# Recommendation scoring: attention-weighted history pooling, then a Dice network

A Trainium2 kernel in Tile, and a series of changes to it. Each change is traced through the code, then its result is given.

The kernel scores 16,384 users in 32 blocks of 512, and each block is cut into 69 chunks; all 2,208 chunks are handled as 1,104 pairs. For a pair, `fetch` gathers embedding rows on GpSimd and transposes them on TensorE. `hidden` forms the attention layer in PSUM, `attend_rows`, `spread` and `attend_tail` turn it into weights, and `pool` sums the weighted rows into `pooled`, while five tail fields go to `pres`. `top1`, `top2` and `top3` then run the final network, per block and, for the last block, per quarter of 128 columns. The dictionary `plan` places nearly every piece of work at a step, `tc.manual_schedule()` issues the steps in that order, and tile slots and tracked reads and writes order the engines.

## The inputs

The reference program's inputs, by name, type and shape:

~~~text
r_batch_user: int32 [16384, 69]
r_batch_label: int32 [16384, 1]
L0_rec_emb: float32 [100001, 96]
L0_rec_W1: float32 [384, 64]
L0_rec_b1: float32 [64]
L0_rec_a1: float32 [64]
L0_rec_W2: float32 [64, 16]
L0_rec_b2: float32 [16]
L0_rec_W3: float32 [16, 1]
L0_rec_b3: float32 [1]
L0_rec_Wf1: float32 [1056, 200]
L0_rec_bf1: float32 [200]
L0_rec_af1: float32 [200]
L0_rec_Wf2: float32 [200, 80]
L0_rec_bf2: float32 [80]
L0_rec_af2: float32 [80]
L0_rec_Wf3: float32 [80, 1]
L0_rec_bf3: float32 [1]
L0_rec_window: float32 [10, 69]
~~~

## The kernel

This version passes the check below.

~~~python
from contextlib import ExitStack
import numpy as np
import concourse.bass as bass
import concourse.tile as tile
from concourse import mybir
from concourse._compat import with_exitstack
from concourse.masks import make_identity
F32 = mybir.dt.float32
I32 = mybir.dt.int32
AF = mybir.ActivationFunctionType
ALU = mybir.AluOpType
PSUM = bass.MemoryType.PSUM
P = 128
B, F, E, G = 16384, 69, 96, 10
ITEM_NUM = 100000
H1, H2 = 64, 16
D1, D2 = 200, 80
DH = D1 // 2
BLK = 512
NBLK = B // BLK
FM = 64
NTAIL = F - FM
NS = BLK // FM
NMAIN = BLK // NS
NCH = NMAIN + NTAIL
NQ = BLK // P
NT = NCH * 4
NCOL = NT + NQ
NPAIR = NBLK * NCH // 2
S_DICE = float(1.0 / np.sqrt(1.0 + 1e-9))
S_BN = float(1.0 / np.sqrt(1.0 + 1e-5))
POOL_LAG = 8
CLOSE = 8
class Pack:
    def __init__(self, **shapes):
        self.places, self.width = {}, 0
        for name, (row, n, m) in shapes.items():
            self.places[name] = slice(row, row + n), slice(self.width, self.width + m)
            self.width += m
    def of(self, tile, name):
        p, c = self.places[name]
        return tile[p, c]
    def fill(self, **values):
        t = np.zeros((P, self.width), np.float32)
        for name, v in values.items():
            p, c = self.places[name]
            t[p, c] = v
        return t
NEAR = Pack(
    W1=(0, E, 4 * H1),
    b1=(E, 1, H1),
    a1=(0, P, 1),
    W2T=(0, H2, 2 * H1),
    W3=(0, H2, 1),
    b2=(0, H2, 1),
    b3=(0, P, 1),
    wtile=(0, P, 2 * G),
)
FAR = Pack(
    wrow=(0, E, NTAIL * G),
    Wf1=(0, E, (G + 1) * D1),
    Wf2=(0, DH, 2 * D2),
    Wf3=(0, D2, 1),
    bf1=(0, DH, 2),
    af1=(0, DH, 2),
    bf2=(0, D2, 1),
    af2=(0, D2, 1),
    bf3=(0, P, 1),
)
@with_exitstack
def rec_kernel(
    ctx: ExitStack,
    tc: tile.TileContext,
    idx: bass.AP,
    emb: bass.AP,
    rows: bass.AP,
    near: bass.AP,
    far: bass.AP,
    out: bass.AP,
):
    nc = tc.nc
    const = ctx.enter_context(tc.tile_pool(name="const", bufs=1))
    ipool = ctx.enter_context(tc.tile_pool(name="ipool", bufs=2))
    upool = ctx.enter_context(tc.tile_pool(name="upool", bufs=14))
    tpool = ctx.enter_context(tc.tile_pool(name="tpool", bufs=4))
    ypool = ctx.enter_context(tc.tile_pool(name="ypool", bufs=6))
    rpool = ctx.enter_context(tc.tile_pool(name="rpool", bufs=2))
    bpool = ctx.enter_context(tc.tile_pool(name="bpool", bufs=2))
    xpool = ctx.enter_context(tc.tile_pool(name="xpool", bufs=1))
    def by_field(ap):
        return ap.rearrange("e (s o) -> e s o", o=1).to_broadcast([ap.shape[0], NS, FM])
    def load_ids(n):
        t = ipool.tile([P, NCOL], I32, tag="ids", name=f"ids{n}")
        nc.sync.dma_start(out=t, in_=idx[n])
        return t
    ids = {0: load_ids(0)}
    wn = const.tile([P, NEAR.width], F32, name="wn")
    nc.sync.dma_start(out=wn, in_=near)
    wf = const.tile([P, FAR.width], F32, name="wf")
    nc.scalar.dma_start(out=wf, in_=far)
    ident = const.tile([P, P], F32, name="ident")
    make_identity(nc, ident)
    w1 = NEAR.of(wn, "W1").rearrange("e (k h) -> e k h", h=H1)
    Cq = const.tile([E + 1, H1], F32, name="Cq")
    nc.vector.tensor_add(Cq[0:E, :], w1[:, 0, :], w1[:, 2, :])
    nc.vector.tensor_copy(Cq[E : E + 1], NEAR.of(wn, "b1"))
    Wp = w1[:, 3, :]
    As = [const.tile([P, NMAIN // 4, H1], F32, name=f"A{i}") for i in range(2)]
    nc.vector.tensor_sub(As[0][0:E, 0, :], w1[:, 1, :], w1[:, 2, :])
    nc.vector.tensor_copy(As[0][0:E, 1:, :], As[0][0:E, 0:1, :].to_broadcast([E, NMAIN // 4 - 1, H1]))
    nc.vector.tensor_copy(As[1][0:E], As[0][0:E])
    A = As[0][0:E, 0, :]
    uTs = [[const.tile([P, 512], F32, name=f"uT{v}_{i}") for i in range(3)] for v in range(4)]
    def ones():
        for i in range(3):
            for v in range(4):
                nc.vector.tensor_copy(
                    uTs[v][i][E:P, :].rearrange("e (s f) -> e s f", f=FM),
                    by_field(ident[E:P, E + v * NS : E + (v + 1) * NS]),
                )
    qTs = []
    for i in range(2):
        t = const.tile([E + 1, BLK], F32, name=f"qT{i}")
        nc.vector.memset(t[E : E + 1, :], 1.0)
        qTs.append(t)
    a1c = NEAR.of(wn, "a1")
    na1c = const.tile([P, 1], F32, name="na1c")
    nc.vector.tensor_scalar(na1c, a1c, -1.0, 1.0, ALU.mult, ALU.add)
    w3 = NEAR.of(wn, "W3")
    w3b = const.tile([H2, E], F32, name="w3b")
    nc.vector.tensor_copy(w3b, w3.to_broadcast([H2, E]))
    b2m = const.tile([H2, P], F32, name="b2m")
    nc.vector.tensor_copy(b2m, NEAR.of(wn, "b2").to_broadcast([H2, P]))
    v2 = const.tile([P, 32], F32, name="v2")
    nc.vector.memset(v2, 0.0)
    vrep = const.tile([P, E], F32, name="vrep")
    bb = const.tile([P, 1], F32, name="bb")
    R = NEAR.of(wn, "wtile")
    wr = FAR.of(wf, "wrow").rearrange("e (f g) -> e f g", g=G)
    wf1 = FAR.of(wf, "Wf1").rearrange("e (k n) -> e k n", n=D1)
    wf2 = FAR.of(wf, "Wf2").rearrange("e (k n) -> e k n", n=D2)
    wf3 = FAR.of(wf, "Wf3")
    bf1c = [FAR.of(wf, "bf1")[:, i : i + 1] for i in range(2)]
    af1c = [FAR.of(wf, "af1")[:, i : i + 1] for i in range(2)]
    bf2c = FAR.of(wf, "bf2")
    af2c = FAR.of(wf, "af2")
    bf3c = FAR.of(wf, "bf3")
    res = const.tile([P, NBLK * NQ], F32, name="res")
    def dice_weights(b, a, name):
        sb, sa, sna = (const.tile(list(b.shape), F32, name=f"{name}_{k}") for k in range(3))
        nc.vector.tensor_scalar_mul(sb, b, S_BN * S_DICE)
        nc.vector.tensor_scalar_mul(sa, a, S_BN)
        nc.vector.tensor_scalar(sna, a, -S_BN, S_BN, ALU.mult, ALU.add)
        return sb, sa, sna
    dice1 = [dice_weights(b, a, f"dice1_{i}") for i, (b, a) in enumerate(zip(bf1c, af1c))]
    dice2 = dice_weights(bf2c, af2c, "dice2")
    with tc.tile_pool(name="prep_ps", bufs=1, space=PSUM) as pps:
        pv = pps.tile([P, E], F32, name="pv")
        nc.tensor.matmul(pv, NEAR.of(wn, "W2T"), w3b, start=True, stop=True)
        nc.vector.tensor_copy(vrep, pv)
        for i in range(2):
            nc.vector.tensor_copy(v2[i * H1 : (i + 1) * H1, i : i + 1], pv[i * H1 : (i + 1) * H1, 0:1])
        pb = pps.tile([P, 1], F32, name="pb")
        nc.tensor.matmul(pb, b2m, w3, start=True, stop=True)
        nc.vector.tensor_add(bb, pb, NEAR.of(wn, "b3"))
    ps_tr = ctx.enter_context(tc.tile_pool(name="ps_tr", bufs=2, space=PSUM))
    ps_h = ctx.enter_context(tc.tile_pool(name="ps_h", bufs=2, space=PSUM))
    ps_x = ctx.enter_context(tc.tile_pool(name="ps_x", bufs=2, space=PSUM))
    ps_acc = ctx.enter_context(tc.tile_pool(name="ps_acc", bufs=1, space=PSUM))
    ps_m = ctx.enter_context(tc.tile_pool(name="ps_m", bufs=1, space=PSUM))
    V = const.tile([E, NTAIL, D1], F32, name="V")
    def tail_weights(f):
        nc.vector.tensor_scalar_mul(V[:, f, :], wf1[:, 0, :], wr[:, f, 0:1])
        for g in range(1, G):
            nc.vector.scalar_tensor_tensor(
                V[:, f, :], wf1[:, g, :], wr[:, f, g : g + 1], V[:, f, :], ALU.mult, ALU.add
            )
    def gather(table, dst, index):
        nc.gpsimd.indirect_dma_start(
            out=dst,
            out_offset=None,
            in_=table,
            in_offset=bass.IndirectOffsetOnAxis(ap=index, axis=0),
        )
    def chunk(c):
        n, k = divmod(c, NCH)
        if n == NBLK - 1:
            k = (k - NTAIL) % NCH
        return n, k
    def head_gather(n):
        q = bpool.tile([P, NQ, E], F32, tag="q", name=f"q{n}")
        for k in range(NQ):
            gather(emb, q[:, k, :], ids[n][:, NT + k : NT + k + 1])
        return q
    def head_turn(n, q):
        pq = ps_x.tile([E, BLK], F32, tag="x", name=f"pq{n}")
        for k in range(NQ):
            nc.tensor.transpose(pq[:, k * P : (k + 1) * P], q[:, k, :], ident)
        nc.vector.tensor_copy(qTs[n % 2][0:E, 0:BLK], pq)
    def head_rows(n):
        for h in range(2):
            pc = ps_x.tile([P, NMAIN // 8, H1], F32, tag="x", name=f"pc{n}_{h}")
            for k in range(NMAIN // 8):
                x = (h * NMAIN // 8 + k) * 4 * NS
                nc.tensor.matmul(pc[E:P, k, :], qTs[n % 2][:, x : x + 4 * NS], Cq, start=True, stop=True)
            nc.scalar.copy(As[n % 2][E:P, h * NMAIN // 8 : (h + 1) * NMAIN // 8, :], pc[E:P])
    turns = [0] * 4
    def room(k):
        v = k % 4 if k < NMAIN else turns.index(min(turns))
        turns[v] += 1
        return uTs[v][turns[v] % len(uTs[v])]
    def fetch(i, between=None):
        u = upool.tile([P, 8, E], F32, tag="u", name=f"u{i}")
        uT = []
        quT = tpool.tile([E, 2, 512], F32, tag="quT", name=f"quT{i}")
        for j in range(2):
            if j == 1 and between:
                between()
            n, k = chunk(2 * i + j)
            ptr = ps_tr.tile([E, 512], F32, tag="tr", name=f"ptr{i}_{j}")
            for t in range(4):
                gather(rows, u[:, 4 * j + t, :], ids[n][:, 4 * k + t : 4 * k + t + 1])
                nc.tensor.transpose(ptr[:, t * P : (t + 1) * P], u[:, 4 * j + t, :], ident)
            q = qTs[n % 2][0:E]
            if k < NMAIN:
                nc.vector.tensor_tensor(
                    quT[:, j, :].rearrange("e (s f) -> e s f", f=FM),
                    ptr.rearrange("e (s f) -> e s f", f=FM),
                    by_field(q[:, k * NS : (k + 1) * NS]),
                    ALU.mult,
                )
            else:
                nc.vector.tensor_tensor(quT[:, j, :], ptr, q[:, 0:BLK], ALU.mult)
            uT.append(room(k))
            nc.scalar.copy(uT[j][0:E], ptr)
        return u, uT, quT
    def hidden(i, uT, quT):
        ph = ps_h.tile([P, 512], F32, tag="h", name=f"ph{i}")
        places = [chunk(2 * i + j) for j in range(2)]
        sums = [ph[j * H1 : (j + 1) * H1, :] for j in range(2)]
        for (n, k), p in zip(places, sums):
            if k >= NMAIN:
                nc.tensor.matmul(p, Cq, qTs[n % 2], start=True, stop=False)
        for j, ((n, k), p) in enumerate(zip(places, sums)):
            if k < NMAIN:
                nc.tensor.matmul(p, As[n % 2][:, k // 4, :], uT[j], start=True, stop=False)
            else:
                nc.tensor.matmul(p, A, uT[j][0:E], start=False, stop=False)
        for j, p in enumerate(sums):
            nc.tensor.matmul(p, Wp, quT[:, j, :], start=False, stop=True)
        y = ypool.tile([P, 512], F32, tag="y", name=f"y{i}")
        nc.scalar.activation(y, ph, AF.Sigmoid, scale=S_DICE)
        nc.scalar.activation(y, y, AF.Identity, bias=a1c, scale=na1c)
        nc.vector.tensor_mul(y, ph, y)
        return y
    def attend_rows(b, n):
        pr = ps_x.tile([P, 512], F32, tag="x", name=f"prow{b}")[0 : 32 * n]
        for k in range(n):
            nc.tensor.matmul(pr[32 * k : 32 * (k + 1), :], v2, ys[b + k], start=True, stop=True)
        row = rpool.tile([P, 512], F32, tag="row", name=f"row{b}")[0 : 32 * n]
        nc.scalar.copy(row, pr)
        bands[b] = row
    def attend_tail(i, j, y, uT):
        n, k = chunk(2 * i + j)
        pa = ps_x.tile([E, 512], F32, tag="x", name=f"pa{i}_{j}")
        nc.tensor.matmul(pa, vrep[j * H1 : (j + 1) * H1, :], y[j * H1 : (j + 1) * H1, :], start=True, stop=True)
        nc.vector.scalar_tensor_tensor(pres[n][:, k - NMAIN, :], pa, bb[0:E], uT[j][0:E], ALU.add, ALU.mult)
    def spread(b, n):
        row = bands.pop(b)
        pt = ps_x.tile([P, 4, n, 32], F32, tag="x", name=f"patt{b}")
        for t in range(4):
            nc.tensor.transpose(
                pt[:, t].rearrange("p k j -> p (k j)"), row[:, t * P : (t + 1) * P], ident[0 : 32 * n, 0 : 32 * n]
            )
        rw = rpool.tile([P, 16, 2, 2 * G], F32, tag="rw", name=f"rw{b}")[:, 0 : 4 * n]
        for j in range(2):
            nc.vector.scalar_tensor_tensor(
                rw[:, :, j, :],
                pt.rearrange("p t k j -> p (t k) j")[:, :, j : j + 1].to_broadcast([P, 4 * n, 2 * G]),
                bb,
                R.rearrange("p (o g) -> p o g", o=1).to_broadcast([P, 4 * n, 2 * G]),
                ALU.add,
                ALU.mult,
            )
        for k in range(n):
            rws[b + k] = rw[:, k::n]
            ys.pop(b + k)
    def pool(i):
        u, rw = us.pop(i), rws.pop(i)
        todo = [(j, *chunk(2 * i + j)) for j in range(2)]
        todo = [(j, n, k) for j, n, k in todo if k < NMAIN]
        if not todo:
            return
        pa = ps_acc.tile([E, 2, NS, G], F32, tag="acc", name=f"acc{i}")
        for j, n, k in todo:
            for t in range(4):
                nc.tensor.matmul(
                    pa[:, j, 2 * t : 2 * t + 2, :].rearrange("e n g -> e (n g)"),
                    u[:, 4 * j + t, :],
                    rw[:, t, j, :],
                    start=True,
                    stop=True,
                )
        if len(todo) == 2:
            _, n, k = todo[0]
            nc.vector.tensor_copy(
                pooled[n][:, :, k * NS : (k + 2) * NS].rearrange("e g s -> e s g"),
                pa.rearrange("e j s g -> e (j s) g"),
            )
        else:
            j, n, k = todo[0]
            nc.vector.tensor_copy(
                pooled[n][:, :, k * NS : (k + 1) * NS].rearrange("e g s -> e s g"), pa[:, j]
            )
    def dice(x, g, p, b, weights):
        sb, sa, sna = weights
        nc.scalar.activation(g, p, AF.Sigmoid, bias=sb, scale=S_BN * S_DICE)
        nc.scalar.activation(g, g, AF.Identity, bias=sa, scale=sna)
        nc.vector.scalar_tensor_tensor(x, p, b, g, ALU.add, ALU.mult)
    KTOP = G + 1 + NTAIL
    def top1(n, cols, h, part, p1):
        if part == 0:
            p1 = ps_m.tile([DH, BLK], F32, tag="m", name=f"p1_{n}_{h}_{cols.start}")[:, cols]
        for k in range(part * KTOP // 4, (part + 1) * KTOP // 4):
            if k < NTAIL:
                w, x = V[:, k], pres[n][:, k, cols]
            elif k == NTAIL:
                w, x = wf1[:, G], qTs[n % 2][0:E, cols]
            else:
                w, x = wf1[:, k - NTAIL - 1], pooled[n][:, k - NTAIL - 1, cols]
            nc.tensor.matmul(p1, w[:, h * DH : (h + 1) * DH], x, start=(k == 0), stop=(k == KTOP - 1))
        if part < 3:
            return p1
        g1 = xpool.tile([DH, BLK], F32, tag="g1", name=f"g1_{n}_{h}_{cols.start}")[:, cols]
        dice(x1s[n][:, h, cols], g1, p1, bf1c[h], dice1[h])
    def top2(n, cols):
        x2 = xpool.tile([D2, BLK], F32, tag="x2", name=f"x2_{n}_{cols.start}")[:, cols]
        g2 = xpool.tile([DH, BLK], F32, tag="g1", name=f"g2_{n}_{cols.start}")[0:D2, cols]
        p2 = ps_m.tile([D2, BLK], F32, tag="m", name=f"p2_{n}_{cols.start}")[:, cols]
        for i in range(2):
            nc.tensor.matmul(p2, wf2[:, i, :], x1s[n][:, i, cols], start=(i == 0), stop=(i == 1))
        dice(x2, g2, p2, bf2c, dice2)
        return x2
    def top3(n, cols, x2):
        k0, k1 = cols.start // P, cols.stop // P
        p3 = ps_m.tile([P, k1 - k0], F32, tag="m", name=f"p3_{n}_{cols.start}")
        for k in range(k1 - k0):
            nc.tensor.matmul(p3[:, k : k + 1], x2[:, k * P : (k + 1) * P], wf3, start=True, stop=True)
        nc.vector.tensor_scalar(res[:, n * NQ + k0 : n * NQ + k1], p3, bf3c, None, ALU.add)
    def store(n):
        p4 = ps_x.tile([n, P], F32, tag="x", name="p4")
        nc.tensor.transpose(p4, res[:, 0:n], ident)
        r = ypool.tile([P, 512], F32, tag="y", name="r")[0:n, 0:P]
        nc.vector.tensor_copy(r, p4)
        nc.sync.dma_start(out=out[0 : n * P].rearrange("(m p) o -> m (p o)", p=P), in_=r)
    def top3_last(x2):
        p3 = ps_m.tile([1, P], F32, tag="m", name="p3_last")
        nc.tensor.matmul(p3, wf3, x2, start=True, stop=True)
        r = ypool.tile([P, 512], F32, tag="y", name="r1")[0:1, 0:P]
        nc.vector.tensor_scalar(r, p3, bf3c[0:1], None, ALU.add)
        nc.sync.dma_start(out=out[B - P :].rearrange("p o -> o p"), in_=r)
    pooled, pres, x1s, x2s, qs, us, hs, ys, bands, rws, p1s = ({} for _ in range(11))
    def top_steps(n, cols):
        def half(h, part):
            if n not in x1s:
                x1s[n] = xpool.tile([DH, 2, BLK], F32, tag="x1", name=f"x1_{n}")
            p1s[n] = top1(n, cols, h, part, p1s.get(n))
        steps = [lambda h=h, part=part: half(h, part) for h in range(2) for part in range(4)]
        steps.append(lambda: x2s.__setitem__(n, top2(n, cols)))
        if n * BLK + cols.stop < B:
            steps.append(lambda: top3(n, cols, x2s.pop(n)))
        else:
            steps.append(lambda: top3_last(x2s.pop(n)))
        return steps
    def rows_of(b, n):
        return lambda: attend_rows(b, n)
    def spread_of(b, n):
        return lambda: spread(b, n)
    def pool_of(k):
        return lambda: pool(k)
    def hidden_of(k):
        return lambda: ys.__setitem__(k, hidden(k, *hs[k]))
    def tails_of(k):
        def work():
            uT = hs.pop(k)[0]
            for j in range(2):
                if chunk(2 * k + j)[1] >= NMAIN:
                    attend_tail(k, j, ys[k], uT)
        return work
    def fetch_of(k, between=()):
        def work():
            for j in range(2):
                n = chunk(2 * k + j)[0]
                if n not in pooled:
                    pooled[n] = bpool.tile([E, G, BLK], F32, tag="pooled", name=f"pooled{n}")
                    pres[n] = xpool.tile([E, NTAIL, BLK], F32, tag=f"pre{n == NBLK - 1}", name=f"pre{n}")
            u, uT, quT = fetch(k, lambda: [w() for w in between])
            us[k], hs[k] = u, (uT, quT)
        return work
    plan = {}
    def at(step, *work):
        plan.setdefault(step, []).extend(work)
    close = NPAIR - CLOSE
    for i in range(close):
        if i >= POOL_LAG:
            at(i, pool_of(i - POOL_LAG))
        if i >= 3 and (i - 3) % 4 == 3:
            at(i, rows_of(i - 6, 4))
        if i >= 3:
            at(i, tails_of(i - 3))
        if i >= 4 and (i - 4) % 4 == 3:
            at(i, spread_of(i - 7, 4))
        if i >= 2:
            at(i, hidden_of(i - 2))
        at(i, fetch_of(i))
    c = close
    at(c, pool_of(c - 8), pool_of(c - 7), tails_of(c - 3), hidden_of(c - 2), fetch_of(c))
    at(c + 1, pool_of(c - 6), pool_of(c - 5), tails_of(c - 2), hidden_of(c - 1), fetch_of(c + 1))
    at(c + 2, rows_of(c - 4, 4), tails_of(c - 1), hidden_of(c), spread_of(c - 4, 4), pool_of(c - 4), fetch_of(c + 2))
    at(c + 3, pool_of(c - 3), pool_of(c - 2), hidden_of(c + 1), fetch_of(c + 3, [hidden_of(c + 2)]))
    at(c + 4, pool_of(c - 1), fetch_of(c + 4, [hidden_of(c + 3)]))
    at(c + 5, rows_of(c, 4), spread_of(c, 4), pool_of(c), fetch_of(c + 5, [hidden_of(c + 4)]))
    at(c + 6, pool_of(c + 1), pool_of(c + 2), fetch_of(c + 6, [hidden_of(c + 5)]))
    at(c + 7, pool_of(c + 3), rows_of(c + 4, 2), fetch_of(c + 7, [spread_of(c + 4, 2), hidden_of(c + 6)]))
    for n in range(NBLK):
        first, end = n * NCH // 2, ((n + 1) * NCH - 1) // 2
        if n > 0:
            at(first - 20, lambda n=n: ids.__setitem__(n, load_ids(n)))
            at(first - 14, lambda n=n: qs.__setitem__(n, head_gather(n)))
            at(first - 11, lambda n=n: head_turn(n, qs.pop(n)))
            at(first - 9, lambda n=n: head_rows(n))
        if n < NBLK - 1:
            for s, work in enumerate(top_steps(n, slice(0, BLK))):
                at(end + POOL_LAG + 4 + s, work)
    for f in range(NTAIL):
        at(2 + 2 * f, lambda f=f: tail_weights(f))
    quarter = [top_steps(NBLK - 1, slice(r * P, (r + 1) * P)) for r in range(NQ)]
    for s in range(10):
        at(c - 4 + s // 3, quarter[0][s])
        at(c + s // 3, quarter[1][s])
    d = NPAIR
    at(d, pool_of(c + 4), hidden_of(c + 7), pool_of(c + 5), *quarter[2][0:4], rows_of(c + 6, 2), *quarter[2][4:8])
    at(d, quarter[2][8], spread_of(c + 6, 2), quarter[2][9], quarter[3][0])
    at(d, pool_of(c + 6), pool_of(c + 7), lambda: store(B // P - 1), *quarter[3][1:])
    with tc.manual_schedule():
        qs[0] = head_gather(0)
        head_turn(0, qs.pop(0))
        head_rows(0)
        ones()
        for i in range(NPAIR + 1):
            for work in plan.pop(i, []):
                work()
    assert not plan
def kernel(**inputs):
    import concourse.bacc as bacc
    from concourse.bass_utils import run_bass_kernel_spmd
    x = {k.removeprefix("L0_rec_").removeprefix("r_"): np.asarray(v) for k, v in inputs.items()}
    user = x["batch_user"].reshape(NBLK, BLK, F)
    main = user[:, :, :FM].reshape(NBLK, NMAIN * 4, P).transpose(0, 2, 1)
    tail = user[:, :, FM:].reshape(NBLK, NQ, P, NTAIL).transpose(0, 2, 3, 1).reshape(NBLK, P, NTAIL * NQ)
    labels = x["batch_label"].reshape(NBLK, NQ, P).transpose(0, 2, 1)
    window = x["window"]
    wtile = np.zeros((2, FM, 2, G), np.float32)
    for n in range(2):
        wtile[n, :, n, :] = window[:, :FM].T
    ids = np.concatenate([main, tail, labels], axis=2)
    def side_by_side(a, n):
        return a.reshape(n, -1, a.shape[1]).transpose(1, 0, 2).reshape(-1, n * a.shape[1])
    arrays = {
        "idx": ids,
        "emb": x["emb"],
        "rows": np.concatenate([x["emb"][:ITEM_NUM], np.zeros((1, E), np.float32)], axis=0),
        "near": NEAR.fill(
            W1=side_by_side(x["W1"], 4),
            b1=x["b1"],
            a1=np.tile(x["a1"], 2)[:, None],
            W2T=np.tile(x["W2"].T, 2),
            W3=x["W3"],
            b2=x["b2"][:, None],
            b3=x["b3"],
            wtile=wtile.reshape(P, 2 * G),
        ),
        "far": FAR.fill(
            wrow=window[:, FM:].T.reshape(-1),
            Wf1=side_by_side(x["Wf1"], G + 1),
            Wf2=side_by_side(x["Wf2"], 2),
            Wf3=x["Wf3"],
            bf1=x["bf1"].reshape(2, DH).T,
            af1=x["af1"].reshape(2, DH).T,
            bf2=x["bf2"][:, None],
            af2=x["af2"][:, None],
            bf3=x["bf3"],
        ),
    }
    arrays = {f"in_{k}": np.ascontiguousarray(v) for k, v in arrays.items()}
    nc = bacc.Bacc("TRN2", target_bir_lowering=False, num_devices=1)
    args = [
        nc.dram_tensor(k, v.shape, mybir.dt.from_np(v.dtype), kind="ExternalInput").ap() for k, v in arrays.items()
    ]
    out = nc.dram_tensor("out_0", (B, 1), F32, kind="ExternalOutput").ap()
    with tile.TileContext(nc) as tc:
        rec_kernel(tc, *args, out)
    r = run_bass_kernel_spmd(nc, [arrays], core_ids=[0])
    return r.results[0]["out_0"]
~~~

## The check

Each version is built for the chip and then run in the instruction-level simulator with its race detector on. The run must end, and the outputs must be finite and agree with the reference within bounds. A version can fail by a data race (a PSUM bank conflict among them), a semaphore race, a deadlock, NaN or inf, wrong values, a read of memory that it has not written, or a refusal by the build. The simulator fills memory that was never written with NaN and refuses most reads of bytes that still belong to an earlier tile. Tile gives a tile its slot at its first write; tiles of one tag take their slots in the order in which the code first writes them, while other ready work may be reordered; a deadlock over slots is found when the kernel is built.

## Change 1, to the kernel above

~~~diff
--- before.py
+++ after.py
@@ -82,8 +82,9 @@
     const = ctx.enter_context(tc.tile_pool(name="const", bufs=1))
     ipool = ctx.enter_context(tc.tile_pool(name="ipool", bufs=2))
     upool = ctx.enter_context(tc.tile_pool(name="upool", bufs=14))
-    tpool = ctx.enter_context(tc.tile_pool(name="tpool", bufs=4))
-    ypool = ctx.enter_context(tc.tile_pool(name="ypool", bufs=6))
+    tpool = ctx.enter_context(tc.tile_pool(name="tpool", bufs=5))
+    hpool = ctx.enter_context(tc.tile_pool(name="hpool", bufs=3))
+    ypool = ctx.enter_context(tc.tile_pool(name="ypool", bufs=8))
     rpool = ctx.enter_context(tc.tile_pool(name="rpool", bufs=2))
     bpool = ctx.enter_context(tc.tile_pool(name="bpool", bufs=2))
     xpool = ctx.enter_context(tc.tile_pool(name="xpool", bufs=1))
@@ -350,13 +351,13 @@
     def store(n):
         p4 = ps_x.tile([n, P], F32, tag="x", name="p4")
         nc.tensor.transpose(p4, res[:, 0:n], ident)
-        r = ypool.tile([P, 512], F32, tag="y", name="r")[0:n, 0:P]
+        r = xpool.tile([n, P], F32, tag="r", name="r")
         nc.vector.tensor_copy(r, p4)
         nc.sync.dma_start(out=out[0 : n * P].rearrange("(m p) o -> m (p o)", p=P), in_=r)
     def top3_last(x2):
         p3 = ps_m.tile([1, P], F32, tag="m", name="p3_last")
         nc.tensor.matmul(p3, wf3, x2, start=True, stop=True)
-        r = ypool.tile([P, 512], F32, tag="y", name="r1")[0:1, 0:P]
+        r = xpool.tile([1, P], F32, tag="r1", name="r1")
         nc.vector.tensor_scalar(r, p3, bf3c[0:1], None, ALU.add)
         nc.sync.dma_start(out=out[B - P :].rearrange("p o -> o p"), in_=r)
     pooled, pres, x1s, x2s, qs, us, hs, ys, bands, rws, p1s = ({} for _ in range(11))
@@ -440,8 +441,10 @@
         at(c + s // 3, quarter[1][s])
     d = NPAIR
     at(d, pool_of(c + 4), hidden_of(c + 7), pool_of(c + 5), *quarter[2][0:4], rows_of(c + 6, 2), *quarter[2][4:8])
-    at(d, quarter[2][8], spread_of(c + 6, 2), quarter[2][9], quarter[3][0])
-    at(d, pool_of(c + 6), pool_of(c + 7), lambda: store(B // P - 1), *quarter[3][1:])
+    at(d, spread_of(c + 6, 2), quarter[2][8], *quarter[3][0:1])
+    at(d, pool_of(c + 6), pool_of(c + 7))
+    at(d, quarter[2][9], lambda: store(B // P - 1))
+    at(d, *quarter[3][1:])
     with tc.manual_schedule():
         qs[0] = head_gather(0)
         head_turn(0, qs.pop(0))
~~~

The change deepens `tpool` and `ypool`, opens a pool `hpool`, gives `r` and `r1` tags of their own in `xpool`, and regroups the steps at `d`. Two things are to be checked: whether all SBUF pools together fit in a partition, and whether the one `ps_m` slot of tag `"m"` is free when `top3` first writes its `p3` after `quarter[3][0]`.

Per partition, `const` takes 55,488 bytes: twelve `uT` tiles 24,576, `wf` 9,696, `As` 8,192, `qTs` 4,096, `V` 4,000, `wn` 1,888 and small tiles 3,040. `ipool` takes 2 × 1,120, `upool` 14 × 3,072, `tpool` 5 × 4,096, `ypool` 8 × 2,048, `rpool` 2 × 4,608, `bpool` 2 × 22,016, and `hpool` has no tile: 190,848 in all. `xpool` asks for two `pre` tags of 10,240, `x1` 4,096, `g1` and `x2` 2,048 each, `r` and `r1` 512 each: 29,696. The Trainium skill's SBUF page leaves 224 − 16 = 208 KiB, 212,992 bytes. The sum is 220,544, so `xpool` finds no room.

`quarter[3][0]` opens a `p1` in the one `"m"` slot with k = 0 to 3. Its other twelve matmuls and its `dice` stand in `*quarter[3][1:]`, behind `quarter[2][9]`, whose `p3` needs that slot. This second fault is a deadlock, but scheduling happens on leaving `TileContext`. Pool space is settled inside `rec_kernel`, so the refusal over `xpool` comes first.

Verdict: the build refuses it.

Result: the version was refused by the build.

~~~text
ValueError: Not enough space for pool "xpool" with 29 kb per partition, max_allocated=0 in MemoryType.SB. There was 21.46875 kb per partition left
  Pool allocated at kernel.py:90
  line 505, in kernel: rec_kernel(tc, *args, out)
~~~

## Change 2, to the kernel above

~~~diff
--- before.py
+++ after.py
@@ -83,6 +83,7 @@
     ipool = ctx.enter_context(tc.tile_pool(name="ipool", bufs=2))
     upool = ctx.enter_context(tc.tile_pool(name="upool", bufs=14))
     tpool = ctx.enter_context(tc.tile_pool(name="tpool", bufs=4))
+    hpool = ctx.enter_context(tc.tile_pool(name="hpool", bufs=3))
     ypool = ctx.enter_context(tc.tile_pool(name="ypool", bufs=6))
     rpool = ctx.enter_context(tc.tile_pool(name="rpool", bufs=2))
     bpool = ctx.enter_context(tc.tile_pool(name="bpool", bufs=2))
@@ -350,13 +351,13 @@
     def store(n):
         p4 = ps_x.tile([n, P], F32, tag="x", name="p4")
         nc.tensor.transpose(p4, res[:, 0:n], ident)
-        r = ypool.tile([P, 512], F32, tag="y", name="r")[0:n, 0:P]
+        r = xpool.tile([n, P], F32, tag="r", name="r")
         nc.vector.tensor_copy(r, p4)
         nc.sync.dma_start(out=out[0 : n * P].rearrange("(m p) o -> m (p o)", p=P), in_=r)
     def top3_last(x2):
         p3 = ps_m.tile([1, P], F32, tag="m", name="p3_last")
         nc.tensor.matmul(p3, wf3, x2, start=True, stop=True)
-        r = ypool.tile([P, 512], F32, tag="y", name="r1")[0:1, 0:P]
+        r = xpool.tile([1, P], F32, tag="r1", name="r1")
         nc.vector.tensor_scalar(r, p3, bf3c[0:1], None, ALU.add)
         nc.sync.dma_start(out=out[B - P :].rearrange("p o -> o p"), in_=r)
     pooled, pres, x1s, x2s, qs, us, hs, ys, bands, rws, p1s = ({} for _ in range(11))
~~~

The change opens a pool `hpool` and moves the output tiles `r` and `r1` from `ypool` to `xpool` under tags of their own. Two things are to be checked: whether the added `xpool` slots and `hpool` fit in SBUF beside the other pools, and whether `r` and `r1` are fully written over the ranges that their stores to `out` read.

Per partition, `const` takes 55,488 bytes, `ipool` 2,240, `upool` 43,008, `tpool` 16,384, `ypool` 12,288, `rpool` 9,216 and `bpool` 44,032, together 182,656. No line takes a tile from `hpool`, so it adds nothing. `xpool` held two `pre` tags of 10,240, `x1` 4,096, `g1` 2,048 and `x2` 2,048. `r` and `r1` are 128 fp32 columns wide, 512 bytes each, which brings it to 29,696. The total of 212,352 stays under 224 KiB less 16 KiB of scratch, about 212,800.

`store` runs with `n` = 127. The transpose of `res[:, 0:n]` fills all 127 × 128 elements of `p4`, `nc.vector.tensor_copy(r, p4)` fills all of `r`, and the DMA reads 127 rows of 128. Blocks 0 to 30 wrote `res` columns 0 to 123 and quarters 0 to 2 wrote 124 to 126; `quarter[2][9]` stands before `store`. In `top3_last` the `tensor_scalar` writes all 128 elements of `r`, and the DMA sends those 128. Each new tag has one tile, so neither waits for a slot.

Verdict: it passes the check.

Result: the version passed the check.

## Change 3, to the kernel above

~~~diff
--- before.py
+++ after.py
@@ -30,6 +30,8 @@
 S_DICE = float(1.0 / np.sqrt(1.0 + 1e-9))
 S_BN = float(1.0 / np.sqrt(1.0 + 1e-5))
 POOL_LAG = 8
+NIDS = 4
+EARLY = 20
 CLOSE = 8
 class Pack:
     def __init__(self, **shapes):
@@ -71,6 +73,7 @@
 def rec_kernel(
     ctx: ExitStack,
     tc: tile.TileContext,
+    idx0: bass.AP,
     idx: bass.AP,
     emb: bass.AP,
     rows: bass.AP,
@@ -89,15 +92,17 @@
     xpool = ctx.enter_context(tc.tile_pool(name="xpool", bufs=1))
     def by_field(ap):
         return ap.rearrange("e (s o) -> e s o", o=1).to_broadcast([ap.shape[0], NS, FM])
+    ids = {0: const.tile([P, NCOL], I32, name="ids0")}
+    nc.sync.dma_start(out=ids[0], in_=idx0)
     def load_ids(n):
-        t = ipool.tile([P, NCOL], I32, tag="ids", name=f"ids{n}")
-        nc.sync.dma_start(out=t, in_=idx[n])
-        return t
-    ids = {0: load_ids(0)}
+        t = ipool.tile([P, NIDS, NCOL], I32, tag="ids", name=f"ids{n}")
+        nc.sync.dma_start(out=t.rearrange("p b n -> p (b n)"), in_=idx[(n - 1) // NIDS])
+        for k in range(NIDS):
+            ids[n + k] = t[:, k, :]
     wn = const.tile([P, NEAR.width], F32, name="wn")
     nc.sync.dma_start(out=wn, in_=near)
     wf = const.tile([P, FAR.width], F32, name="wf")
-    nc.scalar.dma_start(out=wf, in_=far)
+    nc.sync.dma_start(out=wf, in_=far)
     ident = const.tile([P, P], F32, name="ident")
     make_identity(nc, ident)
     w1 = NEAR.of(wn, "W1").rearrange("e (k h) -> e k h", h=H1)
@@ -184,8 +189,8 @@
         )
     def chunk(c):
         n, k = divmod(c, NCH)
-        if n == NBLK - 1:
-            k = (k - NTAIL) % NCH
+        if n == NBLK - 1 and k >= EARLY:
+            k = NMAIN + k - EARLY if k < EARLY + NTAIL else k - NTAIL
         return n, k
     def head_gather(n):
         q = bpool.tile([P, NQ, E], F32, tag="q", name=f"q{n}")
@@ -320,7 +325,8 @@
     KTOP = G + 1 + NTAIL
     def top1(n, cols, h, part, p1):
         if part == 0:
-            p1 = ps_m.tile([DH, BLK], F32, tag="m", name=f"p1_{n}_{h}_{cols.start}")[:, cols]
+            banks, tag = (ps_h, "h") if n == NBLK - 1 and cols.start >= BLK // 2 and h == 1 else (ps_m, "m")
+            p1 = banks.tile([DH, BLK], F32, tag=tag, name=f"p1_{n}_{h}_{cols.start}")[:, cols]
         for k in range(part * KTOP // 4, (part + 1) * KTOP // 4):
             if k < NTAIL:
                 w, x = V[:, k], pres[n][:, k, cols]
@@ -393,7 +399,7 @@
                 n = chunk(2 * k + j)[0]
                 if n not in pooled:
                     pooled[n] = bpool.tile([E, G, BLK], F32, tag="pooled", name=f"pooled{n}")
-                    pres[n] = xpool.tile([E, NTAIL, BLK], F32, tag=f"pre{n == NBLK - 1}", name=f"pre{n}")
+                    pres[n] = xpool.tile([E, NTAIL, BLK], F32, tag="pre", name=f"pre{n}")
             u, uT, quT = fetch(k, lambda: [w() for w in between])
             us[k], hs[k] = u, (uT, quT)
         return work
@@ -425,7 +431,8 @@
     for n in range(NBLK):
         first, end = n * NCH // 2, ((n + 1) * NCH - 1) // 2
         if n > 0:
-            at(first - 20, lambda n=n: ids.__setitem__(n, load_ids(n)))
+            if n % NIDS == 1:
+                at(first - 20, lambda n=n: load_ids(n))
             at(first - 14, lambda n=n: qs.__setitem__(n, head_gather(n)))
             at(first - 11, lambda n=n: head_turn(n, qs.pop(n)))
             at(first - 9, lambda n=n: head_rows(n))
@@ -439,9 +446,9 @@
         at(c - 4 + s // 3, quarter[0][s])
         at(c + s // 3, quarter[1][s])
     d = NPAIR
-    at(d, pool_of(c + 4), hidden_of(c + 7), pool_of(c + 5), *quarter[2][0:4], rows_of(c + 6, 2), *quarter[2][4:8])
-    at(d, quarter[2][8], spread_of(c + 6, 2), quarter[2][9], quarter[3][0])
-    at(d, pool_of(c + 6), pool_of(c + 7), lambda: store(B // P - 1), *quarter[3][1:])
+    at(d, pool_of(c + 4), hidden_of(c + 7), pool_of(c + 5), *quarter[2][0:4], rows_of(c + 6, 2), quarter[2][4])
+    at(d, spread_of(c + 6, 2), *quarter[2][5:8], pool_of(c + 6), quarter[2][8], pool_of(c + 7))
+    at(d, quarter[2][9], quarter[3][0], lambda: store(B // P - 1), *quarter[3][1:])
     with tc.manual_schedule():
         qs[0] = head_gather(0)
         head_turn(0, qs.pop(0))
@@ -464,10 +471,12 @@
     for n in range(2):
         wtile[n, :, n, :] = window[:, :FM].T
     ids = np.concatenate([main, tail, labels], axis=2)
+    groups = np.concatenate([ids[1:], ids[:1]], axis=0).reshape(-1, NIDS, P, NCOL)
     def side_by_side(a, n):
         return a.reshape(n, -1, a.shape[1]).transpose(1, 0, 2).reshape(-1, n * a.shape[1])
     arrays = {
-        "idx": ids,
+        "idx0": ids[0],
+        "idx": groups.transpose(0, 2, 1, 3).reshape(-1, P, NIDS * NCOL),
         "emb": x["emb"],
         "rows": np.concatenate([x["emb"][:ITEM_NUM], np.zeros((1, E), np.float32)], axis=0),
         "near": NEAR.fill(
~~~

The change loads ids four blocks at a time, moves the last block's tail chunks to `EARLY`, merges the `pre` tags, places some `p1` tiles in `ps_h`, and reorders the steps at `d`. Two things are to be checked: whether `top1` has finished reading `pres[NBLK - 2]` before `attend_tail` first writes `pres[NBLK - 1]`, and whether each `ids[n]` selects its block's columns.

`EARLY` = 20 puts the last block's first tail chunk at 31 × 69 + 20 = 2159, the second chunk of pair 1079. `tails_of(i - 3)` runs its `attend_tail` at step 1082, the first write of `pres[31]`. Block 30 has `end` = 1069, so its top steps run at 1081 + s. `half(1, 1)`, the last reader of `pres[30]` (k = 4), is at step 1086. Tag `"pre"` has one slot.

At step 1082 the `scalar_tensor_tensor` of `attend_tail` on VectorE waits for `pres[30]` to be released. That needs `half(1, 0)` at 1085, whose new `p1` needs the one `"m"` slot. The first half's `p1` holds it until its `dice` at 1084, which ends in a VectorE `scalar_tensor_tensor`. Steps are issued in `plan` order, and the Trainium skill's PSUM page calls VectorE's queue strict FIFO, so that instruction stands behind the waiting one. The circle is closed.

The ids are right: group g holds blocks 4g + 1 to 4g + 4 (the last group ends with an unused copy of block 0), and `t[:, k, :]` becomes `ids[n + k]`.

Verdict: it deadlocks.

Result: the version deadlocked.

~~~text
DeadlockException: Deadlock detected!
Tile pre31_70136 (needed by I-70950, InstTensorScalarPtr from kernel.py::272) is waiting for a slot of tag 'pre' of pool 'xpool' (bufs=1); all of that tag's slots are held by pre30_67920.
Tile u1092_71631 (needed by I-71636, InstDMACopy from kernel.py::184) is waiting for a slot of tag 'u' of pool 'upool' (bufs=14); all of that tag's slots are held by u1076_70578, u1077_70633, u1078_70699, u1079_70766, u1082_70962, u1083_71041, u1084_71110, u1085_71177, u1086_71248, u1087_71315, u1088_71368, u1089_71425, u1090_71499, u1091_71572.
If the tiles on a line above must be live at the same time, raise bufs= for their tag or give some of them another tag.
  line 510, in kernel: with tile.TileContext(nc) as tc:
~~~

## Change 4, on top of change 2

~~~diff
--- before.py
+++ after.py
@@ -349,9 +349,9 @@
             nc.tensor.matmul(p3[:, k : k + 1], x2[:, k * P : (k + 1) * P], wf3, start=True, stop=True)
         nc.vector.tensor_scalar(res[:, n * NQ + k0 : n * NQ + k1], p3, bf3c, None, ALU.add)
     def store(n):
-        p4 = ps_x.tile([n, P], F32, tag="x", name="p4")
+        p4 = ps_m.tile([n, P], F32, tag="m", name="p4")
         nc.tensor.transpose(p4, res[:, 0:n], ident)
-        r = xpool.tile([n, P], F32, tag="r", name="r")
+        r = xpool.tile([n, P], F32, tag="g1", name="r")
         nc.vector.tensor_copy(r, p4)
         nc.sync.dma_start(out=out[0 : n * P].rearrange("(m p) o -> m (p o)", p=P), in_=r)
     def top3_last(x2):
@@ -441,8 +441,10 @@
         at(c + s // 3, quarter[1][s])
     d = NPAIR
     at(d, pool_of(c + 4), hidden_of(c + 7), pool_of(c + 5), *quarter[2][0:4], rows_of(c + 6, 2), *quarter[2][4:8])
-    at(d, quarter[2][8], spread_of(c + 6, 2), quarter[2][9], quarter[3][0])
-    at(d, pool_of(c + 6), pool_of(c + 7), lambda: store(B // P - 1), *quarter[3][1:])
+    at(d, spread_of(c + 6, 2), quarter[2][8], *quarter[3][0:1])
+    at(d, pool_of(c + 6), pool_of(c + 7))
+    at(d, quarter[2][9], lambda: store(B // P - 1))
+    at(d, *quarter[3][1:])
     with tc.manual_schedule():
         qs[0] = head_gather(0)
         head_turn(0, qs.pop(0))
~~~

The change puts `p4` in `ps_m` under tag `"m"` and `r` under tag `"g1"`, and regroups the steps at `d`. Two things are to be checked: whether the `"g1"` slot passes between `g2`, `r` and the last `g1` without overlapping lifetimes, and whether each tile of tag `"m"` is released before `p3` and `p4` are first written.

Tag `"g1"` has one slot. Its tiles are first written in the order `g2` in `quarter[2][8]`, `r` in `store`, then `g1` in `quarter[3][3]`. `g2` is last read by the `dice` of `top2`, before `store`; `r` is read only by its DMA. These lifetimes do not overlap, but they make that `g1` wait until `r` has been written from `p4`.

Tag `"m"` also has one slot. `quarter[2][8]` finishes `p2`. Then `quarter[3][0]` writes a `p1` with k = 0 to 3 of 16, and the list goes on to `quarter[2][9]`, where `top3` first writes `p3`. That matmul waits for the slot of `p1`. `p1` is released only after the matmuls k = 4 to 15 and `dice`, in `quarter[3][1]` to `quarter[3][3]`. On TensorE those twelve matmuls are issued behind the waiting `p3`. The Sigmoid in `dice` also writes the `"g1"` tile that follows `r`, `r` needs `p4`, and `p4` follows `p3` in tag `"m"`. Both paths lead back to `p3`, so nothing moves.

Verdict: it deadlocks.

Result: the version deadlocked.

~~~text
DeadlockException: Deadlock detected!
Tile p3_31_256_72698 (needed by I-72699, InstMatmult from kernel.py::349) is waiting for a slot of tag 'm' of pool 'ps_m' (bufs=1); all of that tag's slots are held by p1_31_0_384_72673.
If the tiles on a line above must be live at the same time, raise bufs= for their tag or give some of them another tag.
  line 504, in kernel: with tile.TileContext(nc) as tc:
~~~

## Change 5, to the kernel above

~~~diff
--- before.py
+++ after.py
@@ -30,6 +30,8 @@
 S_DICE = float(1.0 / np.sqrt(1.0 + 1e-9))
 S_BN = float(1.0 / np.sqrt(1.0 + 1e-5))
 POOL_LAG = 8
+NIDS = 4
+EARLY = 20
 CLOSE = 8
 class Pack:
     def __init__(self, **shapes):
@@ -71,6 +73,7 @@
 def rec_kernel(
     ctx: ExitStack,
     tc: tile.TileContext,
+    idx0: bass.AP,
     idx: bass.AP,
     emb: bass.AP,
     rows: bass.AP,
@@ -89,15 +92,17 @@
     xpool = ctx.enter_context(tc.tile_pool(name="xpool", bufs=1))
     def by_field(ap):
         return ap.rearrange("e (s o) -> e s o", o=1).to_broadcast([ap.shape[0], NS, FM])
+    ids = {0: const.tile([P, NCOL], I32, name="ids0")}
+    nc.sync.dma_start(out=ids[0], in_=idx0)
     def load_ids(n):
-        t = ipool.tile([P, NCOL], I32, tag="ids", name=f"ids{n}")
-        nc.sync.dma_start(out=t, in_=idx[n])
-        return t
-    ids = {0: load_ids(0)}
+        t = ipool.tile([P, NIDS, NCOL], I32, tag="ids", name=f"ids{n}")
+        nc.sync.dma_start(out=t.rearrange("p b n -> p (b n)"), in_=idx[(n - 1) // NIDS])
+        for k in range(NIDS):
+            ids[n + k] = t[:, k, :]
     wn = const.tile([P, NEAR.width], F32, name="wn")
     nc.sync.dma_start(out=wn, in_=near)
     wf = const.tile([P, FAR.width], F32, name="wf")
-    nc.scalar.dma_start(out=wf, in_=far)
+    nc.sync.dma_start(out=wf, in_=far)
     ident = const.tile([P, P], F32, name="ident")
     make_identity(nc, ident)
     w1 = NEAR.of(wn, "W1").rearrange("e (k h) -> e k h", h=H1)
@@ -184,8 +189,8 @@
         )
     def chunk(c):
         n, k = divmod(c, NCH)
-        if n == NBLK - 1:
-            k = (k - NTAIL) % NCH
+        if n == NBLK - 1 and k >= EARLY:
+            k = NMAIN + k - EARLY if k < EARLY + NTAIL else k - NTAIL
         return n, k
     def head_gather(n):
         q = bpool.tile([P, NQ, E], F32, tag="q", name=f"q{n}")
@@ -320,7 +325,8 @@
     KTOP = G + 1 + NTAIL
     def top1(n, cols, h, part, p1):
         if part == 0:
-            p1 = ps_m.tile([DH, BLK], F32, tag="m", name=f"p1_{n}_{h}_{cols.start}")[:, cols]
+            banks, tag = (ps_h, "h") if n == NBLK - 1 and cols.start >= BLK // 2 and h == 1 else (ps_m, "m")
+            p1 = banks.tile([DH, BLK], F32, tag=tag, name=f"p1_{n}_{h}_{cols.start}")[:, cols]
         for k in range(part * KTOP // 4, (part + 1) * KTOP // 4):
             if k < NTAIL:
                 w, x = V[:, k], pres[n][:, k, cols]
@@ -393,7 +399,7 @@
                 n = chunk(2 * k + j)[0]
                 if n not in pooled:
                     pooled[n] = bpool.tile([E, G, BLK], F32, tag="pooled", name=f"pooled{n}")
-                    pres[n] = xpool.tile([E, NTAIL, BLK], F32, tag=f"pre{n == NBLK - 1}", name=f"pre{n}")
+                    pres[n] = xpool.tile([E, NTAIL, BLK], F32, tag="pre", name=f"pre{n}")
             u, uT, quT = fetch(k, lambda: [w() for w in between])
             us[k], hs[k] = u, (uT, quT)
         return work
@@ -425,13 +431,17 @@
     for n in range(NBLK):
         first, end = n * NCH // 2, ((n + 1) * NCH - 1) // 2
         if n > 0:
-            at(first - 20, lambda n=n: ids.__setitem__(n, load_ids(n)))
+            if n % NIDS == 1:
+                at(first - 20, lambda n=n: load_ids(n))
             at(first - 14, lambda n=n: qs.__setitem__(n, head_gather(n)))
             at(first - 11, lambda n=n: head_turn(n, qs.pop(n)))
             at(first - 9, lambda n=n: head_rows(n))
-        if n < NBLK - 1:
+        if n < NBLK - 2:
             for s, work in enumerate(top_steps(n, slice(0, BLK))):
                 at(end + POOL_LAG + 4 + s, work)
+        elif n == NBLK - 2:
+            for s, work in enumerate(top_steps(n, slice(0, BLK))):
+                at(end + POOL_LAG + s // 2, work)
     for f in range(NTAIL):
         at(2 + 2 * f, lambda f=f: tail_weights(f))
     quarter = [top_steps(NBLK - 1, slice(r * P, (r + 1) * P)) for r in range(NQ)]
@@ -439,9 +449,9 @@
         at(c - 4 + s // 3, quarter[0][s])
         at(c + s // 3, quarter[1][s])
     d = NPAIR
-    at(d, pool_of(c + 4), hidden_of(c + 7), pool_of(c + 5), *quarter[2][0:4], rows_of(c + 6, 2), *quarter[2][4:8])
-    at(d, quarter[2][8], spread_of(c + 6, 2), quarter[2][9], quarter[3][0])
-    at(d, pool_of(c + 6), pool_of(c + 7), lambda: store(B // P - 1), *quarter[3][1:])
+    at(d, pool_of(c + 4), hidden_of(c + 7), pool_of(c + 5), *quarter[2][0:4], rows_of(c + 6, 2), quarter[2][4])
+    at(d, spread_of(c + 6, 2), *quarter[2][5:8], pool_of(c + 6), quarter[2][8], pool_of(c + 7))
+    at(d, quarter[2][9], quarter[3][0], lambda: store(B // P - 1), *quarter[3][1:])
     with tc.manual_schedule():
         qs[0] = head_gather(0)
         head_turn(0, qs.pop(0))
@@ -464,10 +474,12 @@
     for n in range(2):
         wtile[n, :, n, :] = window[:, :FM].T
     ids = np.concatenate([main, tail, labels], axis=2)
+    groups = np.concatenate([ids[1:], ids[:1]], axis=0).reshape(-1, NIDS, P, NCOL)
     def side_by_side(a, n):
         return a.reshape(n, -1, a.shape[1]).transpose(1, 0, 2).reshape(-1, n * a.shape[1])
     arrays = {
-        "idx": ids,
+        "idx0": ids[0],
+        "idx": groups.transpose(0, 2, 1, 3).reshape(-1, P, NIDS * NCOL),
         "emb": x["emb"],
         "rows": np.concatenate([x["emb"][:ITEM_NUM], np.zeros((1, E), np.float32)], axis=0),
         "near": NEAR.fill(
~~~

The change groups id loads, moves the last block's tail chunks to `EARLY`, merges the `pre` tags, places some `p1` tiles in `ps_h`, and reschedules the last two blocks' top steps. Two things are to be checked: whether `pooled[NBLK - 2]` is complete before `top1` reads it, and whether `pres[NBLK - 2]` is released before `attend_tail` first writes `pres[NBLK - 1]`.

Block 30 spans chunks 2070 to 2138. Its 64 main chunks end at 2133, in pair 1066, and `pool_of(i - POOL_LAG)` pools that pair at step 1074. Its top steps now run at `end + POOL_LAG + s // 2`, which is 1077 + s // 2. The first use of `pooled[30]` is k = 6 in `half(0, 1)`, at step 1077. All 512 columns have been copied three steps earlier.

`pres[30]` is read for k = 0 to 4, in parts 0 and 1 of both halves. The last reader is `half(1, 1)`, s = 5, at step 1079. Its `p1` gets the one `"m"` slot after the `dice` of `half(0, 3)` at step 1078. With `EARLY` = 20 the first tail chunk of block 31 is 2159, in pair 1079, and its `attend_tail` runs at step 1082. Every reader of `pres[30]` is therefore issued before the first write of `pres[31]`. For its slot the VectorE write waits only for matmuls already queued ahead, none of which needs anything behind it, so the single `"pre"` slot passes on.

Verdict: it passes the check.

Result: the version passed the check.

## Change 6, on top of change 5

~~~diff
--- before.py
+++ after.py
@@ -189,8 +189,8 @@
         )
     def chunk(c):
         n, k = divmod(c, NCH)
-        if n == NBLK - 1 and k >= EARLY:
-            k = NMAIN + k - EARLY if k < EARLY + NTAIL else k - NTAIL
+        if n == NBLK - 1:
+            k = (k - NTAIL) % NCH
         return n, k
     def head_gather(n):
         q = bpool.tile([P, NQ, E], F32, tag="q", name=f"q{n}")
~~~

The change restores the earlier `chunk` mapping, under which the last block's tail chunks come first, and leaves the rest of the schedule as it is. Two things are to be checked: whether each quarter's `pooled` columns are written before `top1` reads them, and whether `top1` has finished with `pres[NBLK - 2]` before `attend_tail` first writes `pres[NBLK - 1]` in the shared `"pre"` slot.

Under `k = (k - NTAIL) % NCH`, main chunk k of block 31 is chunk 2144 + k. Quarter 0 needs k = 0 to 15, pairs 1072 to 1079, pooled by step 1087, and its top steps start at 1092. Quarter 1 ends with pair 1087, pooled at 1095, and starts at 1096. Quarter 2 ends with pair 1095, pooled at 1100, and runs at 1104; the last pools of quarter 3 precede `*quarter[3][1:]`. The columns are written in time.

The tail chunks now begin at 2139, the second chunk of pair 1069, so `attend_tail` first writes `pres[31]` at step 1072. `top1` of block 30 reads `pres[30]` from step 1077 to 1079, and tag `"pre"` has one slot. The VectorE write at 1072 therefore waits for those matmuls. The second half needs the one `"m"` slot, which the first `p1` frees only after reading all of `pooled[30]`. Its last columns are copied on VectorE by `pool(1066)` at step 1074, behind the waiting write in VectorE's in-order queue. The circle is closed, and later gathers stop once `upool`'s 14 slots are held.

Verdict: it deadlocks.

Result: the version deadlocked.

~~~text
DeadlockException: Deadlock detected!
Tile pre31_70136 (needed by I-70341, InstTensorScalarPtr from kernel.py::272) is waiting for a slot of tag 'pre' of pool 'xpool' (bufs=1); all of that tag's slots are held by pre30_67920.
Tile u1085_71186 (needed by I-71191, InstDMACopy from kernel.py::184) is waiting for a slot of tag 'u' of pool 'upool' (bufs=14); all of that tag's slots are held by u1066_69948, u1072_70353, u1073_70420, u1074_70492, u1075_70549, u1076_70598, u1077_70647, u1078_70713, u1079_70782, u1080_70850, u1081_70921, u1082_71001, u1083_71068, u1084_71127.
If the tiles on a line above must be live at the same time, raise bufs= for their tag or give some of them another tag.
  line 513, in kernel: with tile.TileContext(nc) as tc:
~~~

## Change 7, to the kernel above

~~~diff
--- before.py
+++ after.py
@@ -82,8 +82,9 @@
     const = ctx.enter_context(tc.tile_pool(name="const", bufs=1))
     ipool = ctx.enter_context(tc.tile_pool(name="ipool", bufs=2))
     upool = ctx.enter_context(tc.tile_pool(name="upool", bufs=14))
-    tpool = ctx.enter_context(tc.tile_pool(name="tpool", bufs=4))
-    ypool = ctx.enter_context(tc.tile_pool(name="ypool", bufs=6))
+    tpool = ctx.enter_context(tc.tile_pool(name="tpool", bufs=5))
+    hpool = ctx.enter_context(tc.tile_pool(name="hpool", bufs=3))
+    ypool = ctx.enter_context(tc.tile_pool(name="ypool", bufs=8))
     rpool = ctx.enter_context(tc.tile_pool(name="rpool", bufs=2))
     bpool = ctx.enter_context(tc.tile_pool(name="bpool", bufs=2))
     xpool = ctx.enter_context(tc.tile_pool(name="xpool", bufs=1))
~~~

The change raises `tpool` from four to five buffers and `ypool` from six to eight, and opens a pool `hpool`. Two things are to be checked: whether all SBUF pools together fit in the usable bytes of a partition, and whether the slots of `quT` and `y` are reused only after their last readers finish.

Per partition `const` takes 55,488 bytes: twelve `uT` tiles of 2,048, `wf` 9,696, two `As` tiles of 4,096, two `qTs` of 2,048, `V` 4,000, `wn` 1,888 and 3,040 of small tiles. `ipool` takes 2,240, `upool` 43,008, `rpool` 9,216 and `bpool` 44,032. `tpool` grows to 5 × 4,096 = 20,480 and `ypool` to 8 × 2,048 = 16,384; `hpool` has no tile. These seven pools sum to 190,848 bytes.

`xpool` needs two `pre` tags of 10,240, `x1` 4,096, `g1` 2,048 and `x2` 2,048, together 28,672. The total is 219,520 bytes. A partition has 224 KiB, of which 16 KiB is descriptor scratch, leaving about 208 KiB. The two deeper pools add 8,192 bytes to a layout that already used 211,328, so `xpool`, opened last, does not fit.

Slot reuse is in order. `quT` is released after the `Wp` matmuls of `hidden`, and `y` after its rows and tail matmuls. A release depends on every accessor, so more buffers only move reuse later.

Verdict: the build refuses it.

Result: the version was refused by the build.

~~~text
ValueError: Not enough space for pool "xpool" with 28 kb per partition, max_allocated=0 in MemoryType.SB. There was 21.46875 kb per partition left
  Pool allocated at kernel.py:90
  line 503, in kernel: rec_kernel(tc, *args, out)
~~~

## Change 8, on top of change 2

~~~diff
--- before.py
+++ after.py
@@ -82,9 +82,9 @@
     const = ctx.enter_context(tc.tile_pool(name="const", bufs=1))
     ipool = ctx.enter_context(tc.tile_pool(name="ipool", bufs=2))
     upool = ctx.enter_context(tc.tile_pool(name="upool", bufs=14))
-    tpool = ctx.enter_context(tc.tile_pool(name="tpool", bufs=4))
+    tpool = ctx.enter_context(tc.tile_pool(name="tpool", bufs=5))
     hpool = ctx.enter_context(tc.tile_pool(name="hpool", bufs=3))
-    ypool = ctx.enter_context(tc.tile_pool(name="ypool", bufs=6))
+    ypool = ctx.enter_context(tc.tile_pool(name="ypool", bufs=8))
     rpool = ctx.enter_context(tc.tile_pool(name="rpool", bufs=2))
     bpool = ctx.enter_context(tc.tile_pool(name="bpool", bufs=2))
     xpool = ctx.enter_context(tc.tile_pool(name="xpool", bufs=1))
@@ -349,9 +349,9 @@
             nc.tensor.matmul(p3[:, k : k + 1], x2[:, k * P : (k + 1) * P], wf3, start=True, stop=True)
         nc.vector.tensor_scalar(res[:, n * NQ + k0 : n * NQ + k1], p3, bf3c, None, ALU.add)
     def store(n):
-        p4 = ps_x.tile([n, P], F32, tag="x", name="p4")
+        p4 = ps_m.tile([n, P], F32, tag="m", name="p4")
         nc.tensor.transpose(p4, res[:, 0:n], ident)
-        r = xpool.tile([n, P], F32, tag="r", name="r")
+        r = xpool.tile([n, P], F32, tag="g1", name="r")
         nc.vector.tensor_copy(r, p4)
         nc.sync.dma_start(out=out[0 : n * P].rearrange("(m p) o -> m (p o)", p=P), in_=r)
     def top3_last(x2):
@@ -441,8 +441,10 @@
         at(c + s // 3, quarter[1][s])
     d = NPAIR
     at(d, pool_of(c + 4), hidden_of(c + 7), pool_of(c + 5), *quarter[2][0:4], rows_of(c + 6, 2), *quarter[2][4:8])
-    at(d, quarter[2][8], spread_of(c + 6, 2), quarter[2][9], quarter[3][0])
-    at(d, pool_of(c + 6), pool_of(c + 7), lambda: store(B // P - 1), *quarter[3][1:])
+    at(d, spread_of(c + 6, 2), quarter[2][8], *quarter[3][0:1])
+    at(d, pool_of(c + 6), pool_of(c + 7))
+    at(d, quarter[2][9], lambda: store(B // P - 1))
+    at(d, *quarter[3][1:])
     with tc.manual_schedule():
         qs[0] = head_gather(0)
         head_turn(0, qs.pop(0))
~~~

The change deepens `tpool` and `ypool`, moves `p4` to tag `"m"` and `r` to tag `"g1"`, and regroups the steps at `d`. Two things are to be checked: whether the single `"m"` slot is free whenever `p3` and `p4` are first written around `quarter[3][0]`, and whether all SBUF pools together fit in a partition.

`quarter[3][0]` writes a `p1` in the single `"m"` slot with k = 0 to 3 of 16. The matmuls k = 4 to 15 and the `dice` that release it stand in `*quarter[3][1:]`. `quarter[2][9]` and `store` come before that list, and their `p3` and `p4` need the same slot, so TensorE meets `p3` while `p1` cannot be finished. That is a deadlock over one slot. It shows only when the work is scheduled, on leaving `TileContext`.

The pools get their space earlier, inside `rec_kernel`. Per partition `const` takes 55,488 bytes, `ipool` 2,240, `upool` 43,008, `tpool` 5 × 4,096 = 20,480, `ypool` 8 × 2,048 = 16,384, `rpool` 9,216 and `bpool` 44,032, together 190,848; `hpool` has no tile. `xpool` holds two `pre` tags of 10,240, `x1` 4,096, `g1` 2,048 with `r` inside that slot, `x2` 2,048 and `r1` 512, together 29,184. The sum is 220,032, against 224 − 16, or about 208 KiB. `xpool` does not fit, and this fault is met first.

Verdict: the build refuses it.

Result: the version was refused by the build.

~~~text
ValueError: Not enough space for pool "xpool" with 28.5 kb per partition, max_allocated=0 in MemoryType.SB. There was 21.46875 kb per partition left
  Pool allocated at kernel.py:90
  line 505, in kernel: rec_kernel(tc, *args, out)
~~~

## Change 9, to the kernel above

~~~diff
--- before.py
+++ after.py
@@ -320,7 +320,8 @@
     KTOP = G + 1 + NTAIL
     def top1(n, cols, h, part, p1):
         if part == 0:
-            p1 = ps_m.tile([DH, BLK], F32, tag="m", name=f"p1_{n}_{h}_{cols.start}")[:, cols]
+            banks, tag = (ps_h, "h") if n == NBLK - 1 and cols.start >= BLK // 2 and h == 1 else (ps_m, "m")
+            p1 = banks.tile([DH, BLK], F32, tag=tag, name=f"p1_{n}_{h}_{cols.start}")[:, cols]
         for k in range(part * KTOP // 4, (part + 1) * KTOP // 4):
             if k < NTAIL:
                 w, x = V[:, k], pres[n][:, k, cols]
@@ -393,7 +394,7 @@
                 n = chunk(2 * k + j)[0]
                 if n not in pooled:
                     pooled[n] = bpool.tile([E, G, BLK], F32, tag="pooled", name=f"pooled{n}")
-                    pres[n] = xpool.tile([E, NTAIL, BLK], F32, tag=f"pre{n == NBLK - 1}", name=f"pre{n}")
+                    pres[n] = xpool.tile([E, NTAIL, BLK], F32, tag="pre", name=f"pre{n}")
             u, uT, quT = fetch(k, lambda: [w() for w in between])
             us[k], hs[k] = u, (uT, quT)
         return work
~~~

The change places the second-half `p1` tiles of the last block's later quarters in `ps_h` and gives all `pres` tiles one tag. Two things are to be checked: whether the `"h"` slots are free for those `p1` tiles beside `ph`, and whether `top1` has finished reading `pres[NBLK - 2]` before `attend_tail` first writes `pres[NBLK - 1]`.

Tag `"h"` has two slots. The last `ph` tiles belong to `hidden_of(c + 6)` at step c + 7 and `hidden_of(c + 7)` near the start of `d`. Each is last read by `nc.vector.tensor_mul(y, ph, y)` inside its own `hidden`. The two `p1` tiles sent to `ps_h` start in `quarter[2][4]` and `quarter[3][4]`, after both, so these slots come free.

Tag `"pre"` has one slot. Block 31's tail chunks come first, so chunk 2139, the second of pair 1069, is a tail, and `tails_of(i - 3)` runs its `attend_tail` at step 1072. That VectorE instruction first writes `pres[31]` and waits for `pres[30]`. Block 30's top steps run at 1069 + 12 + s, so `pres[30]` is read from step 1081 to `half(1, 1)` at 1086. That half needs the one `"m"` slot, held by the first half's `p1` at least until its matmuls have read `pooled[30]`. Pair 1066 supplies the last columns with a VectorE copy at step 1074, queued behind the waiting write on an in-order engine. Gathers run on until `upool`'s 14 slots are held, then everything stands.

Verdict: it deadlocks.

Result: the version deadlocked.

~~~text
DeadlockException: Deadlock detected!
Tile pre31_70182 (needed by I-70387, InstTensorScalarPtr from kernel.py::267) is waiting for a slot of tag 'pre' of pool 'xpool' (bufs=1); all of that tag's slots are held by pre30_67964.
Tile u1085_71197 (needed by I-71202, InstDMACopy from kernel.py::179) is waiting for a slot of tag 'u' of pool 'upool' (bufs=14); all of that tag's slots are held by u1066_69994, u1072_70399, u1073_70466, u1074_70538, u1075_70595, u1076_70644, u1077_70693, u1078_70749, u1079_70806, u1080_70865, u1081_70924, u1082_70996, u1083_71067, u1084_71130.
If the tiles on a line above must be live at the same time, raise bufs= for their tag or give some of them another tag.
  line 502, in kernel: with tile.TileContext(nc) as tc:
~~~

## Change 10, on top of change 5

~~~diff
--- before.py
+++ after.py
@@ -325,8 +325,7 @@
     KTOP = G + 1 + NTAIL
     def top1(n, cols, h, part, p1):
         if part == 0:
-            banks, tag = (ps_h, "h") if n == NBLK - 1 and cols.start >= BLK // 2 and h == 1 else (ps_m, "m")
-            p1 = banks.tile([DH, BLK], F32, tag=tag, name=f"p1_{n}_{h}_{cols.start}")[:, cols]
+            p1 = ps_m.tile([DH, BLK], F32, tag="m", name=f"p1_{n}_{h}_{cols.start}")[:, cols]
         for k in range(part * KTOP // 4, (part + 1) * KTOP // 4):
             if k < NTAIL:
                 w, x = V[:, k], pres[n][:, k, cols]
~~~

The change allocates every `p1` tile from `ps_m` under tag `"m"` again, instead of some from `ps_h`. Two things are to be checked: whether each `p1`, `p2` and `p3` in the steps at `d` releases the one `"m"` slot before the next tile is first written, and whether `dice` has read `p1` before its bank is overwritten.

At `d` the one `"m"` slot serves eight tiles in this order: `p1` in `quarter[2][0:4]`, `p1` from `quarter[2][4]` to `quarter[2][7]`, `p2` in `quarter[2][8]`, `p3` in `quarter[2][9]`, then `p1` from `quarter[3][0]` to `[3]`, `p1` from `[4]` to `[7]`, `p2` in `[8]` and the `p3` of `top3_last` in `[9]`. Two of them have other work between their parts. After `quarter[2][4]` comes `spread_of(c + 6, 2)`, whose `pt` is in `ps_x`. After `quarter[3][0]` comes `store`, whose `p4` is in `ps_x` too. The `pool_of` steps use `ps_acc`. No tile of tag `"m"` starts inside the life of another.

`dice` reads `p1` twice, in the ScalarE Sigmoid and in the VectorE `scalar_tensor_tensor`, both issued in the step of the last matmul, k = 15. The slot is released only after every accessor of the tile, so the next tile's first matmul waits for both reads. `dice` itself needs the one `g1` slot, which the previous `dice` has left. No wait points forward.

Verdict: it passes the check.

Result: the version passed the check.

## Change 11, on top of change 2

~~~diff
--- before.py
+++ after.py
@@ -349,9 +349,9 @@
             nc.tensor.matmul(p3[:, k : k + 1], x2[:, k * P : (k + 1) * P], wf3, start=True, stop=True)
         nc.vector.tensor_scalar(res[:, n * NQ + k0 : n * NQ + k1], p3, bf3c, None, ALU.add)
     def store(n):
-        p4 = ps_x.tile([n, P], F32, tag="x", name="p4")
+        p4 = ps_m.tile([n, P], F32, tag="m", name="p4")
         nc.tensor.transpose(p4, res[:, 0:n], ident)
-        r = xpool.tile([n, P], F32, tag="r", name="r")
+        r = xpool.tile([n, P], F32, tag="g1", name="r")
         nc.vector.tensor_copy(r, p4)
         nc.sync.dma_start(out=out[0 : n * P].rearrange("(m p) o -> m (p o)", p=P), in_=r)
     def top3_last(x2):
~~~

The change allocates `p4` in `store` from `ps_m` under tag `"m"` and `r` from `xpool` under tag `"g1"`. Two things are to be checked: whether the one `"m"` slot is free when `store`, running after `quarter[3][0]`, first writes `p4`, and whether the `"g1"` slot is reused after `r` only when its DMA to `out` has finished.

`quarter[3][0]` is `half(0, 0)` for columns 384 to 511. It takes `p1` from `ps_m`, tag `"m"`, one buffer, and issues matmuls k = 0 to 3 of 16. The next list is `pool_of(c + 6), pool_of(c + 7), lambda: store(B // P - 1), *quarter[3][1:]`, so `store` runs while `p1` still lacks k = 4 to 15 and its `dice`. The transpose into `p4` needs the same slot, with one of one held. `p1` is released after `dice` in `quarter[3][3]`, and the twelve missing matmuls are issued on TensorE behind the waiting transpose.

The release of `r` counts its DMA to `out` as an accessor, so a later `g1` cannot overwrite it early. This order closes a second path. The Sigmoid of that `dice` reads `p1` and first writes a `"g1"` tile, which comes after `r` in the single slot. `r` is written by `nc.vector.tensor_copy(r, p4)`. So `p4` waits for `p1`, `p1` for `g1`, `g1` for `r`, and `r` for `p4`, and none can go on.

Verdict: it deadlocks.

Result: the version deadlocked.

~~~text
DeadlockException: Deadlock detected!
Tile p4_72701 (needed by I-72702, InstMatmult from kernel.py::353) is waiting for a slot of tag 'm' of pool 'ps_m' (bufs=1); all of that tag's slots are held by p1_31_0_384_72676.
If the tiles on a line above must be live at the same time, raise bufs= for their tag or give some of them another tag.
  line 502, in kernel: with tile.TileContext(nc) as tc:
~~~
